# A change to a kernel

A Trainium2 kernel in Tile for eight cores. Each change is traced through the code before it is run; then its result is given, and at the end why.

## The inputs

From the reference program:

~~~python
kernel_name = 'mk_adj_resnorm_d2_adj_r2_dfb6c8'
~~~

The reference program's inputs, by name, type and shape, before any split over the cores:

~~~text
x: bfloat16 [128, 64, 384]
adj: bfloat16 [128, 64, 64]
L0_gnn_wq: bfloat16 [384, 384]
L0_gnn_bq: bfloat16 [384]
L0_gnn_wk: bfloat16 [384, 384]
L0_gnn_bk: bfloat16 [384]
L0_gnn_wv: bfloat16 [384, 384]
L0_gnn_bv: bfloat16 [384]
L0_gnn_wo: bfloat16 [384, 384]
L0_gnn_bo: bfloat16 [384]
L0_gnn_w1: bfloat16 [384, 1536]
L0_gnn_b1: bfloat16 [1536]
L0_gnn_w2: bfloat16 [1536, 384]
L0_gnn_b2: bfloat16 [384]
L0_gnn_alpha1: bfloat16 [384]
L0_gnn_gamma1: bfloat16 [384]
L0_gnn_alpha2: bfloat16 [384]
L0_gnn_gamma2: bfloat16 [384]
L1_gnn_Wl: bfloat16 [2, 384, 384]
L1_gnn_bl: bfloat16 [2, 384]
L1_gnn_Ws: bfloat16 [2, 384, 384]
L1_gnn_bs: bfloat16 [2, 384]
L1_gnn_Wr: bfloat16 [2, 384, 384]
L1_gnn_br: bfloat16 [2, 384]
L1_gnn_ln_w: bfloat16 [2, 384]
L1_gnn_ln_b: bfloat16 [2, 384]
~~~

## The kernel

This version passes the check below. Lines that stand in the diff are not repeated here, as marked.

~~~python
import concourse.tile as tile
import concourse.bass as bass
from concourse import mybir
from concourse.kernels.custom_comms.mesh import tile_mesh_allgather_device
BF = mybir.dt.bfloat16
F32 = mybir.dt.float32
ACTF = mybir.ActivationFunctionType
ALU = mybir.AluOpType
AX = mybir.AxisListType
D = 384
NP = 4
# ... lines 12 to 17 stand in the diff
    shape[axis] = n
    return a.to_broadcast(shape)
def kernel(tc: tile.TileContext, ins: dict, outs: list) -> None:
    nc = tc.nc
    out = outs[0].rearrange("b n d -> (b n) d")
    x = ins["x"].rearrange("b n d -> (b n) d")
    adj = ins["adj"]
    V, S, G, T = nc.vector, nc.scalar, nc.gpsimd, nc.tensor
    SC_ATT = 48 ** -0.5
    SC_GNN = 384 ** -0.5
    group = [list(range(8))]
# ... lines 29 to 36 stand in the diff
        nc.sync.dma_start(out=x_sb[:, 0:2, :], in_=xr[:, 0:2, :])
        nc.sync.dma_start(out=x_sb[:, 2:4, :], in_=xr[:, 2:4, :])
        def wload(nm, src, eng, kt=3, raw=False):
            if raw:
                t = wk.tile([128, kt, src.shape[1]], BF, name=nm, tag="raw", bufs=6)
            else:
                t = cst.tile([128, kt, src.shape[1]], BF, name=nm)
            eng.dma_start(out=t[:], in_=src.rearrange("(k p) d -> p k d", p=128))
            return t
        rows = cst.tile([32, 128], BF, name="rows")
        V.memset(rows[:], 0.0)
        wq_d = wload("wq_d", ins["L0_gnn_wq"], nc.scalar, raw=True)
        wk_d = wload("wk_d", ins["L0_gnn_wk"], nc.scalar, raw=True)
        for k, nm in enumerate(("L0_gnn_bq", "L0_gnn_bk", "L0_gnn_bv")):
            nc.scalar.dma_start(
                out=rows[4 * k:4 * k + 4].rearrange("p (h c) -> p h c", h=2)[:, :, 0:48],
                in_=ins[nm].rearrange("(p h c) -> p h c", h=2, c=48),
            )
        for nm, r0, n in (("L0_gnn_b1", 12, 12), ("L0_gnn_alpha1", 24, 3), ("L0_gnn_gamma1", 27, 3)):
            nc.scalar.dma_start(out=rows[r0:r0 + n], in_=ins[nm].rearrange("(r c) -> r c", c=128))
        adjA = cst.tile([128, NP, 2, 64], BF, name="adjA")
        adjr = adj.rearrange("(q s) i j -> s i q j", s=2)
        for s in range(2):
            nc.sync.dma_start(out=adjA[s * 64:(s + 1) * 64].rearrange("p a g j -> p (a g) j"), in_=adjr[s])
        wv_d = wload("wv_d", ins["L0_gnn_wv"], nc.sync)
        wo_p = cst.tile([128, 4, D], BF, name="wo_p")
        V.memset(wo_p[:], 0.0)
        wor = ins["L0_gnn_wo"].rearrange("(p h c) d -> h c p d", h=2, c=48)
        for hh in range(2):
            nc.sync.dma_start(out=wo_p[hh * 64:hh * 64 + 48], in_=wor[hh])
        rows2 = cst.tile([6, 128], BF, name="rows2")
        nc.scalar.dma_start(out=rows2[0:3], in_=ins["L1_gnn_ln_w"][0].rearrange("(r c) -> r c", c=128))
        nc.scalar.dma_start(out=rows2[3:6], in_=ins["L1_gnn_ln_b"][0].rearrange("(r c) -> r c", c=128))
        def brow(nm, src):
            t = cst.tile([128, D], BF, name=nm)
            nc.sync.dma_start(out=t[:], in_=(src if isinstance(src, bass.AP) else src[:]).partition_broadcast(128))
            return t
        bo_r = brow("bo_r", ins["L0_gnn_bo"])
        nc.sync.dma_start(out=x_sb[:, 4:8, :], in_=xr[:, 4:8, :])
        al1_r = brow("al1_r", ins["L0_gnn_alpha1"])
        ga1_r = brow("ga1_r", ins["L0_gnn_gamma1"])
        b2_r = brow("b2_r", ins["L0_gnn_b2"])
        w1 = wload("w1", ins["L0_gnn_w1"], nc.sync)
        wg_raw = []
        for l in range(2):
            for c in ("Wl", "Ws", "Wr"):
                wg_raw.append(wload(f"raw{c}{l}", ins[f"L1_gnn_{c}"][l], nc.sync, raw=True))
        w2 = wload("w2", ins["L0_gnn_w2"], nc.sync, kt=12)
        al2_r = brow("al2_r", ins["L0_gnn_alpha2"])
        ga2_r = brow("ga2_r", ins["L0_gnn_gamma2"])
        blr = cst.tile([128, 2, D], BF, name="blr")
        bs_row = cst.tile([1, 2, D], BF, name="bs_row")
        for l in range(2):
            nc.sync.dma_start(out=blr[0:64, l, :], in_=ins["L1_gnn_bl"][l].partition_broadcast(64))
            nc.sync.dma_start(out=blr[64:128, l, :], in_=ins["L1_gnn_br"][l].partition_broadcast(64))
        nc.sync.dma_start(out=bs_row[:], in_=ins["L1_gnn_bs"][:].unsqueeze(0))
        lnw_r = brow("lnw_r", ins["L1_gnn_ln_w"][1])
        lnb_r = brow("lnb_r", ins["L1_gnn_ln_b"][1])
        ident = cst.tile([128, 128], BF, name="ident")
        G.memset(ident[:], 0.0)
        G.affine_select(out=ident[:], in_=ident[:], compare_op=ALU.not_equal, fill=1.0, base=0,
                        pattern=[[-1, 128]], channel_multiplier=1)
        neghalf = cst.tile([128, 8], F32, name="neghalf")
        V.memset(neghalf[:], -0.5)
        ones = cst.tile([1, 128], BF, name="ones")
        V.memset(ones[:], 1.0)
        wq_p = cst.tile([128, 3, 8, 64], BF, name="wq_p")
        wk_p = cst.tile([128, 3, 8, 64], BF, name="wk_p")
        V.memset(wq_p[:, :, :, 48:64], 0.0)
        V.memset(wk_p[:, :, :, 48:64], 0.0)
        vbd = [cst.tile([128, 16, 2, 64], BF, name=f"vbd{i}") for i in range(2)]
        for t in vbd:
            V.memset(t[:], 0.0)
        V.tensor_copy(out=wq_p[:, :, :, 0:48], in_=wq_d[:].rearrange("p k (h c) -> p k h c", c=48))
        V.tensor_copy(out=wk_p[:, :, :, 0:48], in_=wk_d[:].rearrange("p k (h c) -> p k h c", c=48))
        pv_ps = P1([128, 38], BF, "pv_ps")
        T.transpose(pv_ps[:, 0:32], rows[:], ident[0:32, 0:32])
        T.transpose(pv_ps[:, 32:38], rows2[:], ident[0:6, 0:6])
        pv = cst.tile([128, 38], F32, name="pv")
        V.tensor_copy(out=pv[:], in_=pv_ps[:])
        bqs = cst.tile([128, 4], F32, name="bqs")
        V.tensor_scalar(out=bqs[:], in0=pv[:, 0:4], scalar1=SC_ATT, scalar2=None, op0=ALU.mult)
        bvT = cst.tile([128, 4], BF, name="bvT")
        V.tensor_copy(out=bvT[:], in_=pv[:, 8:12])
        BQ, BK, B1, AL1, GA1, LW, LB = 0, 4, 12, 24, 27, 32, 35
        ca_ps = P1([128, D], F32, "ca_ps")
        for hp in range(4):
            T.matmul(ca_ps[:], lhsT=bvT[:, hp:hp + 1].to_broadcast([128, 128]), rhs=wo_p[:, hp, :],
                     start=hp == 0, stop=hp == 3)
        c_att = cst.tile([128, D], BF, name="c_att")
        V.tensor_tensor(out=c_att[:], in0=ca_ps[:], in1=bo_r[:], op=ALU.add)
        gb_r = cst.tile([128, D], BF, name="gb_r")
        G.tensor_tensor(out=gb_r[:], in0=ga1_r[:], in1=b2_r[:], op=ALU.add)
        def pow_rstd(v, n, nm):
            r = wk.tile([128, n], F32, name=nm + "r")
            G.tensor_tensor(out=r[:], in0=v[:], in1=neghalf[:, 0:n], op=ALU.pow)
            return r
        def rstd_of(var_ap, n, mulc, eps, nm):
            v = wk.tile([128, n], F32, name=nm + "v")
            V.tensor_scalar(out=v[:], in0=var_ap, scalar1=mulc, scalar2=eps, op0=ALU.mult, op1=ALU.add)
# ... lines 137 to 152 stand in the diff
                    qp = P1([128, 512], F32, "qk_ps")
                    for k in range(3):
                        T.matmul(qp[:], lhsT=W[:, k, 2 * m:2 * m + 2, :].rearrange("p h c -> p (h c)"), rhs=xT[:, k, :],
                                 start=k == 0, stop=k == 2)
                    if eng == 0:
# ... lines 158 to 291 stand in the diff
            r2s = []
# ... lines 293 to 299 stand in the diff
                V.tensor_tensor(out=r2[:], in0=f2[:], in1=x1b[:, t], op=ALU.add)
# ... lines 301 to 306 stand in the diff
            for g in range(2):
                t = pr * 2 + g
                xg = wk.tile([128, D], BF, name="xg", tag="p384", bufs=8)
                G.tensor_tensor(out=xg[:], in0=x_sb[:, t], in1=ga2_r[:], op=ALU.add)
                y = wk.tile([128, D], BF, name="y", tag="v384", bufs=16)
                V.scalar_tensor_tensor(out=y[:], in0=r2s[g][:], scalar=rs[:, g:g + 1], in1=al2_r[:], op0=ALU.mult, op1=ALU.mult)
                y2 = wk.tile([128, D], BF, name="y2", tag="v384", bufs=16)
                V.tensor_tensor(out=y2[:], in0=y[:], in1=xg[:], op=ALU.add)
                st = wk.tile([128, 6], F32, name="st", bufs=4)
                V.bn_stats(out=st[:], in_=y2[:])
# ... lines 317 to 327 stand in the diff
        outr = out.rearrange("(r t p) d -> t p r d", r=8, p=128)
# ... lines 329 to 335 stand in the diff
                        tk = g * 128 + s * 64
                        T.matmul(up[s * 64:(s + 1) * 64, g, :], lhsT=h[:, k, tk:tk + 64], rhs=h[:, k, tk:tk + 64],
                                 start=k == 0 and g == 0, stop=k == 2, skip_group_check=True)
            nm = wk.tile([128, 2], F32, name="nm")
            V.tensor_reduce(out=nm[:], in_=up[:], axis=AX.X, op=ALU.max)
            nms = wk.tile([128, 2], F32, name="nms")
            V.tensor_scalar(out=nms[:], in0=nm[:], scalar1=-SC_GNN, scalar2=None, op0=ALU.mult)
            e = wk.tile([128, 2, 64], BF, name="e")
            z = wk.tile([128, 2], F32, name="z")
# ... lines 345 to 376 stand in the diff
                        for ci, W in enumerate((Wl, Wr)):
# ... lines 378 to 390 stand in the diff
                             start=False, stop=True, skip_group_check=True)
                st = wk.tile([128, 6], F32, name="stg", bufs=4)
# ... lines 393 to 398 stand in the diff
            nmr = wk.tile([128, 2], F32, name="nmr")
            V.scalar_tensor_tensor(out=nmr[:], in0=mv[:, :, 0], scalar=-1.0, in1=rl[:], op0=ALU.mult, op1=ALU.mult)
            ns = []
            for g in range(2):
# ... lines 403 to 410 stand in the diff
                for k in range(3):
                    S.activation(out=hT[1][pr][:, k, :], in_=np_[:, k, :], func=ACTF.Relu,
                                 scale=pv[:, LW + k:LW + k + 1], bias=pv[:, LB + k:LB + k + 1])
                return
            E = V if pr == NP - 1 else G
            mf = wk.tile([128, 2, 2], F32, name="mvf")
            ys = []
            for g in range(2):
                t = pr * 2 + g
                q1 = wk.tile([128, D], BF, name="q1", tag="p384", bufs=8)
                E.tensor_tensor(out=q1[:], in0=ns[g][:], in1=lnw_r[:], op=ALU.mult)
                q2 = wk.tile([128, D], BF, name="q2", tag="p384", bufs=8)
                E.tensor_tensor(out=q2[:], in0=q1[:], in1=lnb_r[:], op=ALU.add)
                y = wk.tile([128, D], BF, name="yf", tag="v384", bufs=16)
                V.scalar_tensor_tensor(out=y[:], in0=q2[:], scalar=0.0, in1=h0[:, t], op0=ALU.max, op1=ALU.add)
                st = wk.tile([128, 6], F32, name="stf", bufs=4)
                V.bn_stats(out=st[:], in_=y[:])
                V.bn_aggr(out=mf[:, g, :], in_=st[:])
                ys.append(y)
            rf = rstd_of(mf[:, :, 1], 2, 1.0, 1e-5, "rlf")
            fin = wk.tile([128, 2, D], BF, name="fin", bufs=2)
            fall = wk.tile([128, 2, 8, D], BF, name="fall", tag="big", bufs=2)
            for g in range(2):
                V.tensor_scalar(out=fin[:, g], in0=ys[g][:], scalar1=mf[:, g, 0:1], scalar2=rf[:, g:g + 1],
                                op0=ALU.subtract, op1=ALU.mult)
# ... lines 436 to 450 stand in the diff
~~~

## The check

Each version is built for the chip and then run in the instruction-level simulator with its race detector on. The run must end, and the outputs must be finite and agree with the reference within bounds. A version can fail by a data race, a semaphore race, a deadlock, NaN or inf, wrong values, a read of memory that it has not written, or a refusal by the build. The simulator fills memory that was never written with NaN and refuses most reads of bytes that still belong to an earlier tile. Tile gives a tile its slot at its first write; tiles of one tag take their slots in the order in which the code first writes them, while other ready work may be reordered; a deadlock over slots is found when the kernel is built. The race detector takes semaphore waits and drains, with what follows from them, as order. Queue order serves between TensorE's matmuls and transposes, except in the row-tile case below; on another engine it does not order a compute instruction's write after an earlier compute instruction's read, whatever the distance. It also counts as data races, when nothing orders them, two engines on one PSUM bank and 32-partition quadrant, reads included; two matmuls from different row tiles of one tiling mode into one bank and quadrant; and two Pool instructions in which different Q7 cores both read or both write the same 16 partitions, the cores being counted from each operand's start partition. A wait on an engine's compute instruction covers its earlier compute instructions. Most reads of SBUF or PSUM bytes last written under another tensor's name are refused, padding included.

## Change 1, to the kernel above

~~~diff
--- before.py
+++ after.py
@@ -12,6 +12,13 @@
 SHARD = ("core_a", "core_b", "hbm")
 def input_shard_spec():
     return {"x": (SHARD, None, None), "adj": (SHARD, None, None)}
+SCHED = """
+q0*10 a0 a1 q1*4 a0 q1*2 a0 q1*2 a0 q1*2 a1 a2 a1 w*2 a1 a0 w*2 m
+a2 a3 a2 a1 w*2 a2 w*2 f0*3 a2 f0*2 a3 f0*2 a3 f0*2 a3 f0*3 y0 a3 y0 y1 f1*4 y0 y1 f1*4 y1 f1*4
+w*10 g00 y2 g01 g00*2 y2 g00 y3 g01*2 g00 g01 g00 y2 g01 g00 y3 g01 g02 g00 g01 y3
+g10 g02*2 g01 g03 g02 g10*2 g11 g02 g10 g03*2 g02 g10 g11*2 g02 g03 g10 g11 g12 g03 g10 g11 g03 g12*2 g11 g03 g13 g12 g11 g13*2 g12 g13 g12 g13 g12 g13
+g00 g01 g02 g03 g10 g11 g12 g13 g13 g13
+"""
 def bc(ap, axis, n):
     a = ap.unsqueeze(axis)
     shape = list(a.shape)
@@ -29,8 +36,9 @@
     with tc.sbuf_pool(name="cst", bufs=1) as cst, tc.sbuf_pool(name="act", bufs=1) as act, tc.sbuf_pool(
         name="wk", bufs=2
     ) as wk, tc.psum_pool(name="ps", bufs=1) as ps:
-        def P1(shape, dt, nm):
-            return ps.tile(shape, dt, tag="bank", bufs=8, name=nm)
+        TAGS = {"m": 3, "s": 2, "t": 1, "o": 2}
+        def P1(shape, dt, nm, tag="m"):
+            return ps.tile(shape, dt, tag=tag, bufs=TAGS[tag], name=nm)
         NOSYNC = mybir.DependencyInfo(mybir.DependencyClass.NoSync, mybir.DependencyReason.DATA)
         x_sb = act.tile([128, 8, D], BF, name="x_sb")
         xr = x.rearrange("(t p) d -> p t d", p=128)
@@ -137,16 +145,20 @@
             return pow_rstd(v, n, nm)
         x1T = [act.tile([128, 3, 512], BF, name=f"x1T{c}") for c in range(2)]
         x1b = act.tile([128, 8, D], BF, name="x1b")
-        last_exp = None
-        for c in range(2):
+        st8 = {}
+        xTs, QKs = {}, {}
+        def qkv(c):
             xT = wk.tile([128, 3, 512], BF, name="xT", bufs=2)
+            xTs[c] = xT
             for p in range(2):
                 xp = P1([128, 3, 256], BF, "xT_ps")
                 for g in range(2):
                     for k in range(3):
                         T.transpose(xp[:, k, g * 128:(g + 1) * 128], x_sb[:, c * 4 + p * 2 + g, k * 128:(k + 1) * 128], ident[:])
                 V.tensor_copy(out=xT[:, :, p * 256:(p + 1) * 256], in_=xp[:])
+                yield
             QK = wk.tile([128, 2, 4, 512], BF, name="QK", tag="big", bufs=2)
+            QKs[c] = QK
             QT, KT = QK[:, 0], QK[:, 1]
             for m in range(4):
                 for (W, O, eng) in ((wq_p, QT, 0), (wk_p, KT, 1)):
@@ -158,134 +170,151 @@
                         S.activation(out=O[:, m, :], in_=qp[:], func=ACTF.Identity, bias=bqs[:, m:m + 1], scale=SC_ATT)
                     else:
                         V.tensor_scalar(out=O[:, m, :], in0=qp[:], scalar1=pv[:, BK + m:BK + m + 1], scalar2=None, op0=ALU.add)
-            for pp in range(2):
-                pr = c * 2 + pp
-                t0 = pp * 256
-                vb = vbd[pr % 2]
-                for g in range(2):
-                    vp = P1([128, 384], F32, "v_ps")
+                    yield
+        def attn(pr):
+            c, pp = pr // 2, pr % 2
+            t0 = pp * 256
+            vb = vbd[pr % 2]
+            for g in range(2):
+                vp = P1([128, 384], F32, "v_ps")
+                for s in range(2):
+                    tk = t0 + g * 128 + s * 64
+                    for k in range(3):
+                        for hh in range(2):
+                            T.matmul(
+                                vp[hh * 64:(hh + 1) * 64, s * 192:(s + 1) * 192],
+                                lhsT=xTs[c][:, k, tk:tk + 64],
+                                rhs=wv_d[:, k, :].rearrange("p (a h c) -> p a h c", h=2, c=48)[:, :, hh, :],
+                                start=k == 0, stop=k == 2)
+                for hh in range(2):
+                    S.copy(out=vb[hh * 64:(hh + 1) * 64, g * 8:(g + 1) * 8, hh, 0:48],
+                           in_=vp[hh * 64:(hh + 1) * 64].rearrange("p (a c) -> p a c", c=48))
+            sp = [P1([128, 8, 64], F32, f"s_ps{hh}", "s") for hh in range(2)]
+            for hh in range(2):
+                T.matmul(sp[hh][:].rearrange("p (g h) j -> p g h j", g=2), lhsT=ident[:], rhs=bc(adjA[:, pr], 2, 4),
+                         start=True, stop=False, skip_group_check=True)
+            for g in range(2):
+                for hp in range(4):
                     for s in range(2):
                         tk = t0 + g * 128 + s * 64
-                        for k in range(3):
-                            for hh in range(2):
-                                T.matmul(
-                                    vp[hh * 64:(hh + 1) * 64, s * 192:(s + 1) * 192],
-                                    lhsT=xT[:, k, tk:tk + 64],
-                                    rhs=wv_d[:, k, :].rearrange("p (a h c) -> p a h c", h=2, c=48)[:, :, hh, :],
-                                    start=k == 0, stop=k == 2)
-                    for hh in range(2):
-                        S.copy(out=vb[hh * 64:(hh + 1) * 64, g * 8:(g + 1) * 8, hh, 0:48],
-                               in_=vp[hh * 64:(hh + 1) * 64].rearrange("p (a c) -> p a c", c=48))
-                sp = [P1([128, 8, 64], F32, f"s_ps{hh}") for hh in range(2)]
-                for hh in range(2):
-                    T.matmul(sp[hh][:].rearrange("p (g h) j -> p g h j", g=2), lhsT=ident[:], rhs=bc(adjA[:, pr], 2, 4),
-                             start=True, stop=False, skip_group_check=True)
+                        for hh in range(2):
+                            T.matmul(
+                                sp[hh][s * 64:(s + 1) * 64, g * 4 + hp, :],
+                                lhsT=QKs[c][:, 0][hh * 64:hh * 64 + 48, hp, tk:tk + 64],
+                                rhs=QKs[c][:, 1][hh * 64:hh * 64 + 48, hp, tk:tk + 64],
+                                start=False, stop=True, skip_group_check=True)
+            mx = wk.tile([128, 2, 8], F32, name="mx")
+            ee = wk.tile([128, 8, 2, 64], BF, name="ee")
+            su = wk.tile([128, 16], F32, name="su")
+            for hh in range(2):
+                V.tensor_reduce(out=mx[:, hh, :], in_=sp[hh][:], axis=AX.X, op=ALU.max, negate=True)
+                for a in range(8):
+                    st8["exp"] = S.activation(out=ee[:, a, hh, :], in_=sp[hh][:, a, :], func=ACTF.Exp,
+                                              bias=mx[:, hh, a:a + 1])
+            V.tensor_reduce(out=su[:], in_=ee[:].rearrange("p a h j -> p (a h) j"), axis=AX.X, op=ALU.add)
+            rc = wk.tile([128, 16], BF, name="rc")
+            with nc.allow_low_precision("bf16 softmax weights"):
+                V.reciprocal(out=rc[:], in_=su[:])
+            Pm = wk.tile([128, 16, 64], BF, name="Pm")
+            V.tensor_tensor(out=Pm[:], in0=ee[:].rearrange("p a h j -> p (a h) j"), in1=bc(rc[:], 2, 64), op=ALU.mult)
+            yield
+            ptp = P1([128, 8, 128], BF, "pt_ps", "t")
+            for a in range(8):
+                T.transpose(ptp[:, a, :], Pm[:, 2 * a:2 * a + 2].rearrange("p h j -> p (h j)"), ident[:])
+            PT = wk.tile([128, 8, 128], BF, name="PT")
+            V.tensor_copy(out=PT[:], in_=ptp[:])
+            yield
+            ssq = wk.tile([128, 2], F32, name="ssq")
+            cTs = []
+            r1s = []
+            for g in range(2):
+                t = pr * 2 + g
+                cp = P1([128, 4, 128], F32, "c_ps", "o")
+                for hp in range(4):
+                    for s in range(2):
+                        T.matmul(cp[:, hp, s * 64:(s + 1) * 64], lhsT=vb[:, g * 8 + s * 4 + hp].rearrange("p h c -> p (h c)"),
+                                 rhs=PT[:, g * 4 + hp, s * 64:(s + 1) * 64], start=True, stop=True)
+                cT = wk.tile([128, 4, 128], BF, name="cT", bufs=4)
+                S.copy(out=cT[:], in_=cp[:])
+                cTs.append(cT)
+            yield
+            for g in range(2):
+                t = pr * 2 + g
+                cT = cTs[g]
+                xc = wk.tile([128, D], BF, name="xc", tag="p384", bufs=8)
+                G.tensor_tensor(out=xc[:], in0=x_sb[:, t], in1=c_att[:], op=ALU.add)
+                op_ = P1([128, D], F32, "o_ps", "o")
+                for hp in range(4):
+                    T.matmul(op_[:], lhsT=cT[:, hp, :], rhs=wo_p[:, hp, :], start=hp == 0, stop=hp == 3)
+                r1 = wk.tile([128, D], BF, name="r1", tag="v384", bufs=16)
+                V.tensor_tensor(out=r1[:], in0=op_[:], in1=xc[:], op=ALU.add)
+                jk = wk.tile([128, D], BF, name="jk", tag="jk", bufs=1)
+                S.activation(out=jk[:], in_=r1[:], func=ACTF.Square, accum_out=ssq[:, g:g + 1])
+                r1s.append(r1)
+            rs = rstd_of(ssq[:], 2, 1.0 / D, 1e-6, "rs1")
+            xns = []
+            for g in range(2):
+                xn = wk.tile([128, D], BF, name="xn", tag="v384", bufs=16)
+                V.tensor_scalar(out=xn[:], in0=r1s[g][:], scalar1=rs[:, g:g + 1], scalar2=None, op0=ALU.mult)
+                xns.append(xn)
+            yield
+            xnp = P1([128, 3, 256], BF, "xn_ps", "t")
+            for g in range(2):
+                t = pr * 2 + g
+                xn = xns[g]
+                for k in range(3):
+                    T.transpose(xnp[:, k, g * 128:(g + 1) * 128], xn[:, k * 128:(k + 1) * 128], ident[:])
+                xa = wk.tile([128, D], BF, name="xa", tag="p384", bufs=8)
+                G.tensor_tensor(out=xa[:], in0=xn[:], in1=al1_r[:], op=ALU.mult)
+                G.tensor_tensor(out=x1b[:, t], in0=xa[:], in1=gb_r[:], op=ALU.add)
+            for k in range(3):
+                V.tensor_scalar(out=x1T[c][:, k, t0:t0 + 256], in0=xnp[:, k, :], scalar1=pv[:, AL1 + k:AL1 + k + 1],
+                                scalar2=pv[:, GA1 + k:GA1 + k + 1], op0=ALU.mult, op1=ALU.add)
+        def masks():
+            m2 = cst.tile([128, 64], BF, name="m2")
+            m3 = cst.tile([128, 64], BF, name="m3")
+            id64 = cst.tile([128, 64], BF, name="id64")
+            G.memset(m2[:], 1.0)
+            G.memset(m3[:], 1.0)
+            G.affine_select(out=m2[:], in_=m2[:], compare_op=ALU.is_gt, fill=0.0, base=0, pattern=[[-1, 64]], channel_multiplier=1)
+            G.affine_select(out=m3[:], in_=m3[:], compare_op=ALU.is_gt, fill=0.0, base=64, pattern=[[1, 64]], channel_multiplier=-1)
+            V.tensor_copy(out=m2[64:128], in_=m3[64:128])
+            V.tensor_copy(out=id64[0:64], in_=ident[0:64, 0:64])
+            V.tensor_copy(out=id64[64:128], in_=ident[64:128, 64:128])
+            adjUL = cst.tile([128, NP * 2 * 2, 64], BF, name="adjUL")
+            adjD = cst.tile([128, NP * 2, 64], BF, name="adjD")
+            aT_ps = P1([128, NP, 2, 128], BF, "aT_ps")
+            for p in range(NP):
                 for g in range(2):
-                    for hp in range(4):
-                        for s in range(2):
-                            tk = t0 + g * 128 + s * 64
-                            for hh in range(2):
-                                T.matmul(
-                                    sp[hh][s * 64:(s + 1) * 64, g * 4 + hp, :],
-                                    lhsT=QT[hh * 64:hh * 64 + 48, hp, tk:tk + 64],
-                                    rhs=KT[hh * 64:hh * 64 + 48, hp, tk:tk + 64],
-                                    start=False, stop=True, skip_group_check=True)
-                mx = wk.tile([128, 2, 8], F32, name="mx")
-                ee = wk.tile([128, 8, 2, 64], BF, name="ee")
-                su = wk.tile([128, 8, 2], F32, name="su")
-                for hh in range(2):
-                    V.tensor_reduce(out=mx[:, hh, :], in_=sp[hh][:], axis=AX.X, op=ALU.max, negate=True)
-                    for a in range(8):
-                        last_exp = S.activation(out=ee[:, a, hh, :], in_=sp[hh][:, a, :], func=ACTF.Exp,
-                                                bias=mx[:, hh, a:a + 1], accum_out=su[:, a, hh:hh + 1])
-                rc = wk.tile([128, 16], BF, name="rc")
-                with nc.allow_low_precision("bf16 softmax weights"):
-                    V.reciprocal(out=rc[:], in_=su[:].rearrange("p a h -> p (a h)"))
-                Pm = wk.tile([128, 16, 64], BF, name="Pm")
-                V.tensor_tensor(out=Pm[:], in0=ee[:].rearrange("p a h j -> p (a h) j"), in1=bc(rc[:], 2, 64), op=ALU.mult)
-                ptp = P1([128, 8, 128], BF, "pt_ps")
-                for a in range(8):
-                    T.transpose(ptp[:, a, :], Pm[:, 2 * a:2 * a + 2].rearrange("p h j -> p (h j)"), ident[:])
-                PT = wk.tile([128, 8, 128], BF, name="PT")
-                V.tensor_copy(out=PT[:], in_=ptp[:])
-                ssq = wk.tile([128, 2], F32, name="ssq")
-                r1s = []
-                for g in range(2):
-                    t = pr * 2 + g
-                    cp = P1([128, 4, 128], F32, "c_ps")
-                    for hp in range(4):
-                        for s in range(2):
-                            T.matmul(cp[:, hp, s * 64:(s + 1) * 64], lhsT=vb[:, g * 8 + s * 4 + hp].rearrange("p h c -> p (h c)"),
-                                     rhs=PT[:, g * 4 + hp, s * 64:(s + 1) * 64], start=True, stop=True)
-                    cT = wk.tile([128, 4, 128], BF, name="cT", bufs=4)
-                    S.copy(out=cT[:], in_=cp[:])
-                    xc = wk.tile([128, D], BF, name="xc", tag="p384", bufs=8)
-                    G.tensor_tensor(out=xc[:], in0=x_sb[:, t], in1=c_att[:], op=ALU.add)
-                    op_ = P1([128, D], F32, "o_ps")
-                    for hp in range(4):
-                        T.matmul(op_[:], lhsT=cT[:, hp, :], rhs=wo_p[:, hp, :], start=hp == 0, stop=hp == 3)
-                    r1 = wk.tile([128, D], BF, name="r1", tag="v384", bufs=16)
-                    V.tensor_tensor(out=r1[:], in0=op_[:], in1=xc[:], op=ALU.add)
-                    jk = wk.tile([128, D], BF, name="jk", tag="jk", bufs=1)
-                    S.activation(out=jk[:], in_=r1[:], func=ACTF.Square, accum_out=ssq[:, g:g + 1])
-                    r1s.append(r1)
-                rs = rstd_of(ssq[:], 2, 1.0 / D, 1e-6, "rs1")
-                xnp = P1([128, 3, 256], BF, "xn_ps")
-                for g in range(2):
-                    t = pr * 2 + g
-                    xn = wk.tile([128, D], BF, name="xn", tag="v384", bufs=16)
-                    V.tensor_scalar(out=xn[:], in0=r1s[g][:], scalar1=rs[:, g:g + 1], scalar2=None, op0=ALU.mult)
-                    for k in range(3):
-                        T.transpose(xnp[:, k, g * 128:(g + 1) * 128], xn[:, k * 128:(k + 1) * 128], ident[:])
-                    xa = wk.tile([128, D], BF, name="xa", tag="p384", bufs=8)
-                    G.tensor_tensor(out=xa[:], in0=xn[:], in1=al1_r[:], op=ALU.mult)
-                    G.tensor_tensor(out=x1b[:, t], in0=xa[:], in1=gb_r[:], op=ALU.add)
-                for k in range(3):
-                    V.tensor_scalar(out=x1T[c][:, k, t0:t0 + 256], in0=xnp[:, k, :], scalar1=pv[:, AL1 + k:AL1 + k + 1],
-                                    scalar2=pv[:, GA1 + k:GA1 + k + 1], op0=ALU.mult, op1=ALU.add)
-        m2 = cst.tile([128, 64], BF, name="m2")
-        m3 = cst.tile([128, 64], BF, name="m3")
-        id64 = cst.tile([128, 64], BF, name="id64")
-        G.memset(m2[:], 1.0)
-        G.memset(m3[:], 1.0)
-        G.affine_select(out=m2[:], in_=m2[:], compare_op=ALU.is_gt, fill=0.0, base=0, pattern=[[-1, 64]], channel_multiplier=1)
-        G.affine_select(out=m3[:], in_=m3[:], compare_op=ALU.is_gt, fill=0.0, base=64, pattern=[[1, 64]], channel_multiplier=-1)
-        V.tensor_copy(out=m2[64:128], in_=m3[64:128])
-        V.tensor_copy(out=id64[0:64], in_=ident[0:64, 0:64])
-        V.tensor_copy(out=id64[64:128], in_=ident[64:128, 64:128])
-        adjUL = cst.tile([128, NP * 2 * 2, 64], BF, name="adjUL")
-        adjD = cst.tile([128, NP * 2, 64], BF, name="adjD")
-        aT_ps = P1([128, NP, 2, 128], BF, "aT_ps")
-        for p in range(NP):
-            for g in range(2):
-                for c in range(2):
-                    T.transpose(aT_ps[c * 64:(c + 1) * 64, p, g, :], adjA[:, p, g, :], ident[:])
-        V.tensor_tensor(out=adjUL[:], in0=aT_ps[:].rearrange("p a g (s i) -> p (a g s) i", s=2), in1=bc(m2[:], 1, 16), op=ALU.mult)
-        G.tensor_tensor(out=adjD[:], in0=adjA[:].rearrange("p a g j -> p (a g) j"), in1=bc(id64[:], 1, 8), op=ALU.mult)
-        wT = []
-        for i in range(6):
-            w = cst.tile([128, 3, D], BF, name=f"wT{i}")
-            for k in range(3):
-                wp = P1([128, 3, 128], BF, "w_ps")
-                for o in range(3):
-                    T.transpose(wp[:, o, :], wg_raw[i][:, o, k * 128:(k + 1) * 128], ident[:])
-                (S.copy if k == 0 else V.tensor_copy)(out=w[:, k, :], in_=wp[:].rearrange("p a b -> p (a b)"))
-            wT.append(w)
+                    for c in range(2):
+                        T.transpose(aT_ps[c * 64:(c + 1) * 64, p, g, :], adjA[:, p, g, :], ident[:])
+            V.tensor_tensor(out=adjUL[:], in0=aT_ps[:].rearrange("p a g (s i) -> p (a g s) i", s=2), in1=bc(m2[:], 1, 16), op=ALU.mult)
+            G.tensor_tensor(out=adjD[:], in0=adjA[:].rearrange("p a g j -> p (a g) j"), in1=bc(id64[:], 1, 8), op=ALU.mult)
+            mk.update(adjUL=adjUL, adjD=adjD)
+            yield
+        mk = {}
+        wT = [cst.tile([128, 3, D], BF, name=f"wT{i}") for i in range(6)]
+        def gw():
+            for i in range(6):
+                for k in range(3):
+                    wp = P1([128, 3, 128], BF, "w_ps")
+                    for o in range(3):
+                        T.transpose(wp[:, o, :], wg_raw[i][:, o, k * 128:(k + 1) * 128], ident[:])
+                    (S.copy if k == 0 else V.tensor_copy)(out=wT[i][:, k, :], in_=wp[:].rearrange("p a b -> p (a b)"))
+                    yield
         h0 = act.tile([128, 8, D], BF, name="h0")
         hT = [[wk.tile([128, 3, 256], BF, name=f"hT{l}_{p}", tag="hT", bufs=8) for p in range(NP)] for l in range(2)]
-        fTs = []
-        last_silu = None
-        for c in range(2):
+        fTs = {}
+        def ff1(c):
             fT = wk.tile([128, 12, 512], BF, name="fT", tag="big", bufs=2)
-            fTs.append(fT)
+            fTs[c] = fT
             for m in range(12):
                 fp = P1([128, 512], F32, "f_ps")
                 for k in range(3):
-                    mi = T.matmul(fp[:], lhsT=w1[:, k, m * 128:(m + 1) * 128], rhs=x1T[c][:, k, :], start=k == 0, stop=k == 2)
-                    if k == 0:
-                        tc.add_manual_dep(mi.ins, last_exp.ins.name, NOSYNC, reason="psum slots")
-                last_silu = S.activation(out=fT[:, m, :], in_=fp[:], func=ACTF.Silu, bias=pv[:, B1 + m:B1 + m + 1])
-                tc.add_manual_dep(last_silu.ins, last_exp.ins.name, NOSYNC, reason="act table order")
+                    T.matmul(fp[:], lhsT=w1[:, k, m * 128:(m + 1) * 128], rhs=x1T[c][:, k, :], start=k == 0, stop=k == 2)
+                st8["silu"] = S.activation(out=fT[:, m, :], in_=fp[:], func=ACTF.Silu, bias=pv[:, B1 + m:B1 + m + 1])
+                tc.add_manual_dep(st8["silu"].ins, st8["exp"].ins.name, NOSYNC, reason="act table order")
+                yield
         def ff2(pr):
             fT = fTs[pr // 2]
             ssq2 = wk.tile([128, 2], F32, name="ssq2")
@@ -293,7 +322,7 @@
             for g in range(2):
                 t = pr * 2 + g
                 tk = (pr % 2) * 256 + g * 128
-                f2 = P1([128, D], F32, "f2_ps")
+                f2 = P1([128, D], F32, "f2_ps", "o")
                 for m in range(12):
                     T.matmul(f2[:], lhsT=fT[:, m, tk:tk + 128], rhs=w2[:, m, :], start=m == 0, stop=m == 11)
                 r2 = wk.tile([128, D], BF, name="r2", tag="v384", bufs=16)
@@ -301,6 +330,8 @@
                 jk = wk.tile([128, D], BF, name="jk2", tag="jk", bufs=1)
                 S.activation(out=jk[:], in_=r2[:], func=ACTF.Square, accum_out=ssq2[:, g:g + 1])
                 r2s.append(r2)
+                if g == 0:
+                    yield
             rs = rstd_of(ssq2[:], 2, 1.0 / D, 1e-6, "rs2")
             mv = wk.tile([128, 2, 2], F32, name="mv")
             ys = []
@@ -317,11 +348,14 @@
                 V.bn_aggr(out=mv[:, g, :], in_=st[:])
                 ys.append(y2)
             rl = rstd_of(mv[:, :, 1], 2, 1.0, 1e-5, "rl")
-            hp_ = P1([128, 3, 256], BF, "h_ps")
             for g in range(2):
                 t = pr * 2 + g
                 V.tensor_scalar(out=h0[:, t], in0=ys[g][:], scalar1=mv[:, g, 0:1], scalar2=rl[:, g:g + 1],
                                 op0=ALU.subtract, op1=ALU.mult)
+            yield
+            hp_ = P1([128, 3, 256], BF, "h_ps", "t")
+            for g in range(2):
+                t = pr * 2 + g
                 for k in range(3):
                     T.transpose(hp_[:, k, g * 128:(g + 1) * 128], h0[:, t, k * 128:(k + 1) * 128], ident[:])
             V.tensor_copy(out=hT[0][pr][:], in_=hp_[:])
@@ -329,7 +363,7 @@
         def gnn(l, pr):
             Wl, Ws, Wr = wT[l * 3:(l + 1) * 3]
             h = hT[l][pr]
-            up = P1([128, 2, 64], F32, "u_ps")
+            up = P1([128, 2, 64], F32, "u_ps", "s")
             for k in range(3):
                 for g in range(2):
                     for s in range(2):
@@ -345,32 +379,13 @@
             for g in range(2):
                 ei = S.activation(out=e[:, g, :], in_=up[:, g, :], func=ACTF.Exp, bias=nms[:, g:g + 1], scale=SC_GNN,
                                   accum_out=z[:, g:g + 1])
-                tc.add_manual_dep(ei.ins, last_silu.ins.name, NOSYNC, reason="act table order")
-            ep = P1([128, 2, 128], BF, "e_ps")
-            for g in range(2):
-                for c in range(2):
-                    T.transpose(ep[c * 64:(c + 1) * 64, g, :], e[:, g, :], ident[:])
-            UL = wk.tile([128, 2, 128], BF, name="UL")
-            V.tensor_tensor(out=UL[:], in0=ep[:],
-                            in1=adjUL[:, pr * 4:pr * 4 + 4, :].rearrange("p (g s) i -> p g (s i)", g=2), op=ALU.mult)
-            dl = wk.tile([128, 64], BF, name="dl", bufs=1)
-            sd = wk.tile([128, 2], F32, name="sd")
-            dg = wk.tile([128, 2], F32, name="dg")
-            for g in range(2):
-                V.scalar_tensor_tensor(out=dl[:], in0=e[:, g, :], scalar=1.0, in1=adjD[:, pr * 2 + g, :],
-                                       op0=ALU.mult, op1=ALU.mult, accum_out=dg[:, g:g + 1])
-            for g in range(2):
-                V.scalar_tensor_tensor(out=dl[:], in0=e[:, g, :], scalar=1.0, in1=adjA[:, pr, g, :],
-                                       op0=ALU.mult, op1=ALU.mult, accum_out=sd[:, g:g + 1])
-            den = wk.tile([128, 2], F32, name="den")
-            V.scalar_tensor_tensor(out=den[:], in0=z[:], scalar=1e-10, in1=sd[:], op0=ALU.mult, op1=ALU.add)
-            den2 = wk.tile([128, 2], F32, name="den2")
-            V.tensor_tensor(out=den2[:], in0=den[:], in1=den[:], op=ALU.mult)
-            mv = wk.tile([128, 2, 2], F32, name="mvg")
-            cs = []
+                tc.add_manual_dep(ei.ins, st8["silu"].ins.name, NOSYNC, reason="act table order")
+            yield
+            hlrs = []
             for g in range(2):
                 tk = g * 128
-                hlr = wk.tile([128, 2, D], BF, name="hlr", bufs=4)
+                hlr = wk.tile([128, 2, D], BF, name="hlr", bufs=6)
+                hlrs.append(hlr)
                 for s in range(2):
                     lr = P1([128, D], F32, "lr_ps")
                     for k in range(3):
@@ -378,13 +393,40 @@
                             T.matmul(lr[ci * 64:(ci + 1) * 64, :], lhsT=h[:, k, tk + s * 64:tk + s * 64 + 64], rhs=W[:, k, :],
                                      start=k == 0, stop=k == 2)
                     V.tensor_tensor(out=hlr[:, s, :], in0=lr[:], in1=blr[:, l, :], op=ALU.add)
+                yield
+            ep = P1([128, 2, 128], BF, "e_ps", "t")
+            for g in range(2):
+                for c in range(2):
+                    T.transpose(ep[c * 64:(c + 1) * 64, g, :], e[:, g, :], ident[:])
+            UL = wk.tile([128, 2, 128], BF, name="UL")
+            V.tensor_tensor(out=UL[:], in0=ep[:],
+                            in1=mk["adjUL"][:, pr * 4:pr * 4 + 4, :].rearrange("p (g s) i -> p g (s i)", g=2), op=ALU.mult)
+            dl = wk.tile([128, 64], BF, name="dl", bufs=1)
+            sd = wk.tile([128, 2], F32, name="sd")
+            dg = wk.tile([128, 2], F32, name="dg")
+            for g in range(2):
+                V.scalar_tensor_tensor(out=dl[:], in0=e[:, g, :], scalar=1.0, in1=mk["adjD"][:, pr * 2 + g, :],
+                                       op0=ALU.mult, op1=ALU.mult, accum_out=dg[:, g:g + 1])
+            for g in range(2):
+                V.scalar_tensor_tensor(out=dl[:], in0=e[:, g, :], scalar=1.0, in1=adjA[:, pr, g, :],
+                                       op0=ALU.mult, op1=ALU.mult, accum_out=sd[:, g:g + 1])
+            den = wk.tile([128, 2], F32, name="den")
+            V.scalar_tensor_tensor(out=den[:], in0=z[:], scalar=1e-10, in1=sd[:], op0=ALU.mult, op1=ALU.add)
+            den2 = wk.tile([128, 2], F32, name="den2")
+            V.tensor_tensor(out=den2[:], in0=den[:], in1=den[:], op=ALU.mult)
+            yield
+            mv = wk.tile([128, 2, 2], F32, name="mvg")
+            cs = []
+            for g in range(2):
+                tk = g * 128
+                hlr = hlrs[g]
                 hs_ps = P1([128, D], F32, "hs_ps")
                 T.matmul(hs_ps[:], lhsT=ones[:], rhs=bs_row[:, l, :], start=True, stop=False)
                 for k in range(3):
                     T.matmul(hs_ps[:], lhsT=h[:, k, tk:tk + 128], rhs=Ws[:, k, :], start=False, stop=k == 2)
                 hsd = wk.tile([128, D], BF, name="hsd", bufs=4)
                 S.activation(out=hsd[:], in_=hs_ps[:], func=ACTF.Identity, scale=dg[:, g:g + 1])
-                cx = P1([128, D], F32, "cx_ps")
+                cx = P1([128, D], F32, "cx_ps", "o")
                 T.matmul(cx[:], lhsT=ident[:], rhs=hsd[:], start=True, stop=False, skip_group_check=True)
                 for s in range(2):
                     T.matmul(cx[s * 64:(s + 1) * 64, :], lhsT=UL[:, g, s * 64:(s + 1) * 64], rhs=hlr[:, s, :],
@@ -393,6 +435,8 @@
                 V.bn_stats(out=st[:], in_=cx[:])
                 V.bn_aggr(out=mv[:, g, :], in_=st[:])
                 cs.append(cx)
+                if g == 0:
+                    yield
             vv = wk.tile([128, 2], F32, name="vv")
             V.scalar_tensor_tensor(out=vv[:], in0=den2[:], scalar=1e-12, in1=mv[:, :, 1], op0=ALU.mult, op1=ALU.add)
             rl = pow_rstd(vv, 2, "rlg")
@@ -403,8 +447,9 @@
                 n_ = wk.tile([128, D], BF, name="n_", tag="v384", bufs=16)
                 S.activation(out=n_[:], in_=cs[g][:], func=ACTF.Identity, scale=rl[:, g:g + 1], bias=nmr[:, g:g + 1])
                 ns.append(n_)
+            yield
             if l == 0:
-                np_ = P1([128, 3, 256], BF, "n_ps")
+                np_ = P1([128, 3, 256], BF, "n_ps", "t")
                 for g in range(2):
                     for k in range(3):
                         T.transpose(np_[:, k, g * 128:(g + 1) * 128], ns[g][:, k * 128:(k + 1) * 128], ident[:])
@@ -436,15 +481,18 @@
             for g in range(2):
                 tile_mesh_allgather_device(tc, fall[:, g], fin[:, g], "R p f -> S p R f", replica_groups=group)
                 nc.sync.dma_start(out=outr[pr * 2 + g], in_=fall[:, g])
-        ff2(0)
-        ff2(1)
-        gnn(0, 0)
-        gnn(0, 1)
-        ff2(2)
-        gnn(1, 0)
-        ff2(3)
-        gnn(1, 1)
-        gnn(0, 2)
-        gnn(0, 3)
-        gnn(1, 2)
-        gnn(1, 3)
+        gens = {"w": gw(), "m": masks()}
+        for c in range(2):
+            gens[f"q{c}"] = qkv(c)
+            gens[f"f{c}"] = ff1(c)
+        for p in range(NP):
+            gens[f"a{p}"] = attn(p)
+            gens[f"y{p}"] = ff2(p)
+            for l in range(2):
+                gens[f"g{l}{p}"] = gnn(l, p)
+        for tok in SCHED.split():
+            n, _, k = tok.partition("*")
+            for _ in range(int(k or 1)):
+                next(gens[n], None)
+        for g_ in gens.values():
+            assert next(g_, 0) == 0
~~~

### Trace

1. The diff, hunk by hunk.
   - The `SCHED` string is added.
   - `P1` splits the one 8-buffer tag into tags m 3, s 2, t 1 and o 2 (8 banks).
   - `qkv`, `attn`, `masks`, `gw` and `ff1` become generators. `su` is now made by a `tensor_reduce` over `ee`.
   - `ff2` yields twice; `f2_ps` goes to o and `h_ps` to t.
   - `gnn` yields six times: `u_ps` in s, `e_ps` and `n_ps` in t, `cx_ps` in o, `lr_ps` and `hs_ps` in m. `hlr` goes from 4 to 6 buffers and moves ahead of `e_ps`.
   - A driver loop steps the generators and ends with an assert.

2. Do the generators run out, so that the assert holds?
   - `gw` yields 18 times and gets 2+2+2+2+10 = 18. `qkv` yields 10 times; q0 gets 10 and q1 gets 4+2+2+2 = 10.
   - `ff1` gets 12 each: 3+2+2+2+3 and 4+4+4. `attn` has 5 parts and each a-token appears 5 times. `ff2` has 3 parts and each y appears 3 times.
   - `gnn` has 7 parts; every g reaches 7, and extras return through `next(gens[n], None)`.
   - The assert's `next(g_, 0)` gives 0 everywhere.

3. Is data written before it is read in trace order?
   - `f0` starts after a1's fifth part, so `x1T[0]` is complete. `f1` starts after a3's fifth, so `x1T[1]` is complete.
   - `wT` is complete before the first g00, and `mk` is filled by `m` in line 1. hT[0][p] is written in y p's third part: y2's precedes g02 and y3's precedes g03. hT[1][p] is written in g0p's seventh, ahead of g1p's first in all four cases. No stale read follows.

4. `vbd[0]` is rewritten by a2 part 1, after a0 part 3 has read it. `vbd[1]` is rewritten by a3 part 1, after a1 part 3. The padding columns 48:64 keep their memset zeros. Tile tracks these write-after-read pairs, so this closes.

5. The new `su` reduction: `ee` [128, 8, 2, 64] is viewed as (a h) = 16 rows of 64, reduced to [128, 16] in F32. `rc` keeps the same a,h order. It is a legal VectorE reduction along the free dimension, and the values match the former accumulator to bf16 rounding.

6. PSUM sizes: `s_ps` is 8*64*4 = 2048 bytes, `pt_ps` 8*128*2 = 2048, `aT_ps` 4*2*128*2 = 2048. Each fits one 2 KiB bank, and 3+2+1+2 = 8 banks, which is what the Trainium skill's PSUM page gives per partition. `hlr` grows by 2*1536 = 3072 bytes, which is small.

7. Tag "big" has 2 buffers. fT0 needs QK0 finished (a0 and a1 part 1 come earlier); fT1 needs QK1 finished (a2 and a3 part 1). `fall` of g10 needs fT0, last read by y1 part 2, and g11's needs fT1, last read by y3 part 2. These close.

8. Tag s: one `attn` holds both buffers only within part 1, and `u_ps` is released within its own part. Tag t holds one bank, always written and evacuated in the same part. Both close.

9. `e` and `z` have 2 buffers and live from part 1 to part 4. In the fourth line the trace has g02(1), g10(1), g02(2,3), g03(1), g02(4). Does the third `e` block? It waits for g02's `e`, whose readers in g02(4) need nothing from g03(1). Those readers are other ready work and can go ahead, so no cycle is shown.

10. `hlr` lives from parts 2 and 3 to parts 5 and 6, two tiles per `gnn`. At g03(2,3) the holders are g02, g10 and g03, six tiles. At g11(2,3) they are g10, g03 and g11, since g02(6) has passed. That is six of six, which closes.

11. Tag o, 2 buffers. `cx = P1([128, D], F32, "cx_ps", "o")` for g=0 is written in part 5. `V.bn_stats(out=st[:], in_=cx[:])` reads it, but the last reader is `S.activation(out=n_[:], in_=cs[g][:], ...)` in part 6. Its scale and bias come from `vv`, which reads `mv[:, :, 1]` for both g, so it also needs g=1's `cx`. One `gnn` thus holds one bank between parts 5 and 6 and needs a second inside part 6.

12. The trips in order.
   - g00(5), g01(4), g00(6): one bank held, the second taken, both released.
   - g01(5), g00(7), y3(2), g01(6): `f2_ps` of y3 borrows the second bank and returns it after `r2`; fine.
   - g02(5), g10(4), g03(2,3), g02(6): fine.
   - g10(5), g11(2,3), g02(7), g03(4), g10(6): fine.

13. The next stretch reads `g10 g11 g12 g03 g10 g11 g03`. Tokens of g03 so far: `g03`, `g03*2`, then `g03` after g02, so 4 parts done. Tokens of g11: `g11`, `g11*2`, and the `g11` before g12, so 4 done. The stretch is therefore g10(6), g11(4), g12(1), g03(5), g10(7), g11(5), g03(6).
   - g03(5) writes cx(g03,0) into one o bank, held.
   - g10(7) takes no PSUM: l is 1.
   - g11(5) writes cx(g11,0) into the other bank, held.
   - g03(6) must write cx(g03,1), and no bank is left.

14. Can either holder let go? cx(g03,0) is released by g03's `n_`, which needs `rl` and `nmr`, hence cx(g03,1) itself. cx(g11,0) is released by g11's `n_`, which needs cx(g11,1), written in g11(6), later in the tag's order than cx(g03,1). First writes of one tag keep code order, so reordering other work cannot help, unlike in step 9. The cycle is closed and independent of timing.

15. After it, g12(5), g13(4), g12(6), g13(5), g12(7), g13(6) hold at most two. The fault is only at the g03/g11 crossing.

16. Weighing: the token counts, data order, bank total and the other tags close. The o tag demands three live `cx_ps` tiles with two slots on every schedule, and such a slot cycle is met when the kernel is built, before any value or race can be seen. The forecast is a deadlock.

Verdict before the run: it deadlocks (chance of passing: 5 in 100).

### Result

The version deadlocked.

~~~text
concourse.bass_interp.DeadlockException: Deadlock detected!
Tile cx_ps_2287 (needed by I-2288, InstMatmult from kernel.py::430) is waiting for a slot of tag 'o' of pool 'ps' (bufs=2); all of that tag's slots are held by cx_ps_2216, cx_ps_2273.
Tile den2_2409 (needed by I-2410, InstTensorTensor from kernel.py::416) is waiting for a slot of tag 'den2' (without tag= or offset=, a tile's tag is its name) of pool 'wk' (bufs=2); all of that tag's slots are held by den2_2143, den2_2185.
If the tiles on a line above must be live at the same time, raise bufs= for their tag or give some of them another tag.
Core 0, ins I-2289, InstMatmult from kernel.py::432 deadlocked waiting for instruction I-2288, InstMatmult from kernel.py::430 to start in instruction I-2289
Core 0, ins I-2290, InstMatmult from kernel.py::432 deadlocked waiting for instruction I-2289, InstMatmult from kernel.py::432 to start in instruction I-2290
Core 0, ins I-2290, InstMatmult from kernel.py::432 deadlocked waiting for instruction I-2288, InstMatmult from kernel.py::430 to start in instruction I-2290
Core 0, ins I-2292, InstBNStats from kernel.py::435 deadlocked waiting for instruction I-2290, InstMatmult from kernel.py::432 to complete in instruction I-2292
Core 0, ins I-2292, InstBNStats from kernel.py::435 deadlocked waiting for instruction I-2289, InstMatmult from kernel.py::432 to complete in instruction I-2292
Core 0, ins I-2292, InstBNStats from kernel.py::435 deadlocked waiting for instruction I-2288, InstMatmult from kernel.py::430 to complete in instruction I-2292
Core 0, ins I-2293, InstBNStatsAggregate from kernel.py::436 deadlocked waiting for instruction I-2292, InstBNStats from kernel.py::435 to complete in instruction I-2293
Core 0, ins I-2295, InstTensorScalarPtr from kernel.py::441 deadlocked waiting for instruction I-2293, InstBNStatsAggregate from kernel.py::436 to complete in instruction I-2295
[cut]
~~~

## Trying a fix

Steps 13 and 14 found it: `cx_ps_2287` is g03's second tile, `cx_ps_2216` and `cx_ps_2273` are g03's and g11's first, filling `o`. `den2_2409` is g12's, behind g03's and g11's. The repair can run g03(6) before g11(5); swapping those tokens costs no bank.

~~~diff
--- before.py
+++ after.py
@@ -17,5 +17,5 @@
 a2 a3 a2 a1 w*2 a2 w*2 f0*3 a2 f0*2 a3 f0*2 a3 f0*2 a3 f0*3 y0 a3 y0 y1 f1*4 y0 y1 f1*4 y1 f1*4
 w*10 g00 y2 g01 g00*2 y2 g00 y3 g01*2 g00 g01 g00 y2 g01 g00 y3 g01 g02 g00 g01 y3
-g10 g02*2 g01 g03 g02 g10*2 g11 g02 g10 g03*2 g02 g10 g11*2 g02 g03 g10 g11 g12 g03 g10 g11 g03 g12*2 g11 g03 g13 g12 g11 g13*2 g12 g13 g12 g13 g12 g13
+g10 g02*2 g01 g03 g02 g10*2 g11 g02 g10 g03*2 g02 g10 g11*2 g02 g03 g10 g11 g12 g03 g10 g03 g11 g12*2 g11 g03 g13 g12 g11 g13*2 g12 g13 g12 g13 g12 g13
 g00 g01 g02 g03 g10 g11 g12 g13 g13 g13
 """
~~~

g03 now takes and releases both `o` banks before g11 takes its first, and the later g12 and g13 parts never need a third. `den2`, `UL` and `dg` peak at two, `hlr` at six. Token counts and the order from `hT[1][3]` to g13 are unchanged. The remaining risk is a race or a value fault that the build's deadlock hid, such as one in the regrouped PSUM tags or the left-out lines; none is visible. Chance of passing: 87 in 100.

The patched version passed the check.

The pass confirms that swapping one pair of tokens clears both waits and that the build had hidden no fault that the check finds; the patched version was not run on a chip. The patch cures the fault for the check. It keeps every yield and tag, and gives up only the placing of g11's fifth part between g03's fifth and sixth. The recount shows no other crossing in tag o to mend. It also corrects the count given for `hlr` with the patch: in code order at most five of its six buffers are live, not six.

## Why change 1 failed

The deciding rule is that tiles of one tag are first written in code order, as the stated check has it, so a generator parked between two tiles that are released together must find a slot for the second. Before the change each `gnn` call took and released both its `cx` tiles before the next call's code, and one tag of 8 buffers served all PSUM tiles.

On a chip. The build stops while the instructions are being ordered, so no program exists and nothing reaches a chip.

The trace in hindsight. The forecast was right. Steps 11, 13 and 14 decided it, and they hold. The recount agrees: before the stretch g03 and g11 reach 4 and 3 parts, and the first g11 token inside it is part 4. Step 9 has one slip of place: g02(1) stands near the end of the third line of `SCHED`, not in the fourth; the order it gives for those parts is right. Step 10 counts one `hlr` tile too many in each place. g02(5) comes before g03(2,3) and g10(5) before g11(2,3), and part 5 is the last reader of a call's first `hlr`, so five tiles are live each time, not six; its conclusion that the tag closes stands. Step 9 treated `e` and `z` but not `den2`, the second waiting tag of the message. `den2` is last read by `vv`, in part 6, so its wait follows from the same block. The patched version bears this out: it changes neither the buffers nor the place of `den2` in the code, and both waits are gone.

To carry over. When a yield is put between two tiles of one tag whose release needs both, walk the schedule string token by token, count the slots of that tag that parked generators hold, and see that the next first write in the tag still finds a free one.
